# A change to a kernel

A Trainium2 kernel in Tile for eight cores. Each change is traced through the code before it is run; then its result is given, and at the end why.

## The inputs

From the reference program:

~~~python
kernel_name = 'mk_flamingo_gated_d1_seqx_r4_38a899'
~~~

The reference program's inputs, by name, type and shape, before any split over the cores:

~~~text
x: bfloat16 [8, 256, 256]
ctx_512: bfloat16 [8, 256, 128]
g_xattn: bfloat16 [1]
g_ffn: bfloat16 [1]
L0_xattn_Wq: bfloat16 [256, 256]
L0_xattn_bq: bfloat16 [256]
L0_xattn_Wk: bfloat16 [128, 256]
L0_xattn_bk: bfloat16 [256]
L0_xattn_Wv: bfloat16 [128, 256]
L0_xattn_bv: bfloat16 [256]
L0_xattn_Wo: bfloat16 [256, 256]
L0_xattn_bo: bfloat16 [256]
L0_ffn_w1: bfloat16 [8, 256, 704]
L0_ffn_w3: bfloat16 [8, 256, 704]
L0_ffn_w2: bfloat16 [8, 704, 256]
~~~

## The kernel

This version passes the check below.

~~~python
from concourse import bass, mybir
from concourse.libnrt import ArmIdentity, get_dma_mask_from_physical
BF = mybir.dt.bfloat16
F32 = mybir.dt.float32
ALU = mybir.AluOpType
ACT = mybir.ActivationFunctionType
AX = mybir.AxisListType
GROUPS = [list(range(8))]
EIGHT = ("core_a", "core_b", "hbm")
PLACE = {a.logical: a.pa for a in (ArmIdentity(k, n=128) for k in range(128))}
LIMIT = 78.0
F0 = (0, 384)
FN = (384, 320)
def split_mask(mask, n):
    engines = [k for k in range(16) if mask >> k & 1]
    return [sum(1 << k for k in engines[i::n]) for i in range(n)]
def input_shard_spec():
    return {
        "x": (EIGHT, None, None),
        "ctx_512": (EIGHT, None, None),
        "L0_ffn_w1": (EIGHT, None, None),
        "L0_ffn_w3": (EIGHT, None, None),
        "L0_ffn_w2": (EIGHT, None, None),
    }
def kernel(tc, ins, outs):
    nc = tc.nc
    with (
        tc.sbuf_pool(name="const", bufs=1) as cp,
        tc.sbuf_pool(name="work", bufs=2) as wp,
        tc.sbuf_pool(name="pt", bufs=8) as ptp,
        tc.psum_pool(name="ps_s", bufs=2) as pss,
        tc.psum_pool(name="ps_m", bufs=4) as psm,
    ):
        with tc.manual_schedule():
            body(tc, nc, ins, outs[0], cp, wp, ptp, pss, psm)
def body(tc, nc, ins, out, cp, wp, ptp, pss, psm):
    xcr = cp.tile([128, 2, 256], BF, name="xcr")
    x2r = cp.tile([128, 2, 256], BF, name="x2r")
    every = cp.tile([128, 2, 8, 256], BF, name="every")
    safe_all = cp.tile([16, 8, 4], BF, name="safe_all")
    xcr_x = cp.tile([128, 2, 256], BF, name="xcr_x")
    x2r_x = cp.tile([128, 2, 256], BF, name="x2r_x")
    every_x = cp.tile([128, 2, 8, 256], BF, name="every_x")
    brow = cp.tile([128, 2, 16, 32], BF, name="brow")
    nc.vector.memset(brow[:], 0.0)
    ones = cp.tile([128, 256], BF, name="ones")
    nc.vector.memset(ones[:], 1.0)
    zeros = cp.tile([128, 272], BF, name="zeros")
    nc.vector.memset(zeros[:], 0.0)
    wk_pad = cp.tile([128, 16, 32], BF, name="wk_pad")
    nc.vector.memset(wk_pad[:, :, 16:32], 0.0)
    wq_pad = cp.tile([128, 2, 16, 32], BF, name="wq_pad")
    nc.vector.memset(wq_pad[:, :, :, 16:32], 0.0)
    member = cp.tile([128, 4], BF, name="member")
    nc.vector.memset(member[:], 0.0)
    for j in range(4):
        nc.vector.memset(member[32 * j:32 * j + 32, j:j + 1], 1.0)
    bv_row = cp.tile([128, 256], BF, name="bv_row")
    nc.vector.memset(bv_row[:], 0.0)
    wo = cp.tile([128, 3, 256], BF, name="wo")
    nc.vector.memset(wo[:, 2, :], 0.0)
    v_aug = cp.tile([128, 2, 16, 17], BF, name="v_aug")
    nc.vector.memset(v_aug[:, :, :, 16:17], 1.0)
    x_sb = cp.tile([128, 2, 256], BF, name="x_sb")
    x_in = ins["x"][0, :, :].rearrange("(p t) d -> t p d", t=2)
    nc.sync.dma_start(out=x_sb[:, 0, :], in_=x_in[0])
    ctx_sb = cp.tile([128, 2, 128], BF, name="ctx_sb")
    nc.scalar.dma_start(out=ctx_sb[:], in_=ins["ctx_512"][0, :, :].rearrange("(p k) c -> p k c", k=2))
    wk_sb = cp.tile([128, 256], BF, name="wk_sb")
    nc.sync.dma_start(out=wk_sb[:], in_=ins["L0_xattn_Wk"][:, :])
    wq_sb = cp.tile([128, 2, 256], BF, name="wq_sb")
    nc.scalar.dma_start(out=wq_sb[:], in_=ins["L0_xattn_Wq"][:, :].rearrange("(k p) c -> p k c", p=128))
    nc.scalar.preload_act_table(ACT.Exp)
    nc.sync.dma_start(out=x_sb[:, 1, :], in_=x_in[1])
    wv_sb = cp.tile([128, 256], BF, name="wv_sb")
    nc.sync.dma_start(out=wv_sb[:], in_=ins["L0_xattn_Wv"][:, :])
    nc.sync.dma_start(out=bv_row[0:1, :], in_=ins["L0_xattn_bv"][:].unsqueeze(0))
    nc.sync.dma_start(out=wo[0:1, 2, :], in_=ins["L0_xattn_bo"][:].unsqueeze(0))
    nc.sync.dma_start(out=wo[:, 0:2, :], in_=ins["L0_xattn_Wo"][:, :].rearrange("(k p) o -> p k o", p=128))
    g_sb = cp.tile([128, 2], BF, name="g_sb")
    nc.sync.dma_start(out=g_sb[:, 0:1], in_=ins["g_xattn"][:].unsqueeze(0).partition_broadcast(128))
    nc.sync.dma_start(out=g_sb[:, 1:2], in_=ins["g_ffn"][:].unsqueeze(0).partition_broadcast(128))
    w1_sb = cp.tile([128, 2, 704], BF, name="w1_sb")
    w3_sb = cp.tile([128, 2, 704], BF, name="w3_sb")
    w2_sb = cp.tile([128, 6, 256], BF, name="w2_sb")
    nc.sync.dma_start(out=w1_sb[:], in_=ins["L0_ffn_w1"][0, :, :].rearrange("(k p) f -> p k f", p=128))
    nc.sync.dma_start(out=w3_sb[:], in_=ins["L0_ffn_w3"][0, :, :].rearrange("(k p) f -> p k f", p=128))
    nc.sync.dma_start(out=w2_sb[:, 0:5, :], in_=ins["L0_ffn_w2"][0, 0:640, :].rearrange("(k p) f -> p k f", p=128))
    nc.sync.dma_start(out=w2_sb[0:64, 5, :], in_=ins["L0_ffn_w2"][0, 640:704, :])
    mhalf = cp.tile([128, 1], F32, name="mhalf")
    nc.gpsimd.memset(mhalf[:], -0.5)
    for i, b in ((1, "L0_xattn_bk"), (0, "L0_xattn_bq")):
        nc.gpsimd.dma_start(out=brow[0:1, i, :, 0:16], in_=ins[b][:].unsqueeze(0).rearrange("o (h i) -> o h i", i=16))
    ident = cp.tile([128, 128], BF, name="ident")
    nc.gpsimd.affine_select(
        out=ident[:], in_=ones[:, 0:128], compare_op=ALU.is_equal, fill=0.0, base=0,
        pattern=[[-1, 128]], channel_multiplier=1,
    )
    tg = cp.tile([128, 2], F32, name="tg")
    warm = psm.tile([128, 256], F32, name="warm", tag="m")
    def warm_up(n):
        for _ in range(n):
            nc.tensor.matmul(warm[:], lhsT=ones[:, 0:128], rhs=ones[:], start=True, stop=True)
    def turn(src, dst, evac):
        n = src.shape[1] // 128
        ps = psm.tile([128, n, 128], BF, name="ps_t", tag="m")
        for k in range(n):
            nc.tensor.transpose(ps[:, k, :], src[:, k * 128:(k + 1) * 128], ident[:])
        evac(out=dst, in_=ps[:])
    def rstd(var, name, eps=1e-5):
        rs = wp.tile([128, 1], F32, name=name)
        nc.gpsimd.tensor_scalar(out=rs[:], in0=var, scalar1=eps, scalar2=None, op0=ALU.add)
        nc.gpsimd.tensor_tensor(out=rs[:], in0=rs[:], in1=mhalf[:], op=ALU.pow)
        return rs
    ctxT = cp.tile([128, 2, 128], BF, name="ctxT")
    kT = cp.tile([128, 4, 256], BF, name="kT")
    km = cp.tile([128, 4], F32, name="km")
    km4 = cp.tile([128, 4, 4], BF, name="km4")
    qTs = [cp.tile([128, 4, 128], BF, name=f"qT{t}") for t in range(2)]
    safes = [cp.tile([128, 1], F32, name=f"safe{g}") for g in range(4)]
    mvs = [cp.tile([128, 2], F32, name=f"mv{t}") for t in range(2)]
    xnTs = [cp.tile([128, 2, 128], BF, name=f"xnT{t}") for t in range(2)]
    wk_l = wk_pad[:].rearrange("p h i -> p (h i)")
    wq_l = wq_pad[:].rearrange("p k h i -> p k (h i)")
    b_l = brow[:].rearrange("p b h i -> p b (h i)")
    V, A = nc.vector.tensor_copy, nc.scalar.copy
    def stats(t):
        st = wp.tile([128, 6], F32, name="st")
        nc.vector.bn_stats(out=st[:], in_=x_sb[:, t, :])
        nc.vector.bn_aggr(out=mvs[t][:], in_=st[:])
        return rstd(mvs[t][:, 1:2], "rs")
    def normed(t, rs):
        xn = wp.tile([128, 256], BF, name="xn")
        nc.vector.tensor_scalar(out=xn[:], in0=x_sb[:, t, :], scalar1=mvs[t][:, 0:1], scalar2=rs[:], op0=ALU.subtract, op1=ALU.mult)
        return xn
    def bias(ps, b, c, n):
        nc.tensor.matmul(ps, lhsT=b_l[:, b, c * 128:(c + 1) * 128], rhs=ones[:, 0:n], start=True, stop=False)
    def idle(ps, n):
        for _ in range(n):
            nc.tensor.matmul(ps, lhsT=zeros[:, 0:128], rhs=ones[:, 0:ps.shape[1]], start=False, stop=False)
    def key(ps, c):
        nc.tensor.matmul(ps, lhsT=wk_l[:, c * 128:(c + 1) * 128], rhs=ctxT[:], start=False, stop=True)
    def query(ps, t, c):
        for k in range(2):
            nc.tensor.matmul(ps, lhsT=wq_l[:, k, c * 128:(c + 1) * 128], rhs=xnTs[t][:, k, :], start=False, stop=(k == 1))
    def bound_keys(c, n):
        nc.vector.tensor_reduce(out=km[:, c:c + n], in_=kT[:, c:c + n, :], axis=AX.X, op=ALU.max, apply_absolute_value=True)
        nc.gpsimd.tensor_tensor(
            out=km4[:, c:c + n, :], in0=km[:, c:c + n].unsqueeze(2).to_broadcast([128, n, 4]),
            in1=member[:].unsqueeze(1).to_broadcast([128, n, 4]), op=ALU.mult,
        )
    def largest(qm, src):
        nc.vector.tensor_reduce(out=qm, in_=src, axis=AX.X, op=ALU.max, apply_absolute_value=True)
    def bound(c2, qm, b_ps):
        pr = wp.tile([128, 2, 4], BF, name="pr")
        nc.vector.tensor_tensor(
            out=pr[:], in0=km4[:, 2 * c2:2 * c2 + 2, :], in1=qm[:].unsqueeze(2).to_broadcast([128, 2, 4]), op=ALU.mult,
        )
        nc.tensor.matmul(b_ps, lhsT=ones[:, 0:128], rhs=pr[:].rearrange("p c j -> p (c j)"), start=True, stop=True)
    def judge(g, b_ps, limit):
        ok = wp.tile([128, 8], F32, name="ok")
        nc.vector.tensor_scalar(
            out=ok[:], in0=b_ps, scalar1=limit, scalar2=None, op0=ALU.is_le, op1=ALU.min, accum_out=safes[g][:],
        )
    def queries(t, c2, extra=0):
        ps = psm.tile([128, 264], F32, name="q_ps", tag="m")
        for cc in range(2):
            q = ps[:, cc * 128:cc * 128 + 128]
            bias(q, 0, c2 * 2 + cc, 128)
            idle(q, extra)
            query(q, t, c2 * 2 + cc)
        return ps
    def largest_queries(ps):
        qm = wp.tile([128, 2], F32, name="qm")
        largest(qm[:], ps[:, 0:256].rearrange("p (c q) -> p c q", c=2))
        return qm
    def judge_queries(t, c2, ps):
        judge(2 * t + c2, ps[:, 256:264], 4.0 * LIMIT)
    def judge_queries(t, c2, ps):
        judge(2 * t + c2, ps[:, 256:264], 4.0 * LIMIT)
    def keep_queries(t, c2, ps, scale=1.0):
        nc.vector.tensor_scalar(
            out=qTs[t][:, c2 * 2:c2 * 2 + 2, :], in0=ps[:, 0:256].rearrange("p (c q) -> p c q", c=2),
            scalar1=scale, scalar2=0.25, op0=ALU.mult, op1=ALU.mult,
        )
    def values(extra=0):
        ps = psm.tile([128, 2, 256], F32, name="ps_v", tag="m")
        for k in range(2):
            nc.tensor.matmul(ps[:, k, :], lhsT=ctxT[:, k, :], rhs=wv_sb[:], start=True, stop=False)
            idle(ps[:, k, :], extra)
            nc.tensor.matmul(ps[:, k, :], lhsT=ones[:, 0:128], rhs=bv_row[:], start=False, stop=True)
        return ps
    def keep_values(ps):
        nc.vector.tensor_copy(out=v_aug[:, :, :, 0:16], in_=ps[:].rearrange("p k (h i) -> p k h i", i=16))
    pts = {}
    o_pss = {}
    ys = {}
    oTs = {}
    rls = {}
    def scores_in(n, shift=None):
        t, c2, jp = n // 4, n // 2 % 2, n % 2
        s_ps = pss.tile([128, 2, 2, 2, 128], F32, name="s_ps", tag="s")
        if shift is not None:
            for jj in range(2):
                j = jp * 2 + jj
                for cc in range(2):
                    nc.tensor.matmul(
                        s_ps[:, jj, cc, :, :], lhsT=minus[32 * j:32 * j + 16, :],
                        rhs=shift[32 * j:32 * j + 16, c2 * 2 + cc, :].unsqueeze(1).to_broadcast([16, 2, 128]),
                        start=(cc == 0), stop=False,
                    )
        for cc in range(2):
            for kc in range(2):
                for jj in range(2):
                    j, c = jp * 2 + jj, c2 * 2 + cc
                    nc.tensor.matmul(
                        s_ps[:, jj, cc, kc, :],
                        lhsT=kT[32 * j:32 * j + 16, c, kc * 128:(kc + 1) * 128],
                        rhs=qTs[t][32 * j:32 * j + 16, c, :],
                        start=(shift is None), stop=(shift is None or (cc == 1 and kc == 1)),
                    )
        return s_ps
    def scores_out(n, s_ps, shift=None):
        t, c2 = n // 4, n // 2 % 2
        pt = ptp.tile([128, 2, 2, 2, 128], BF, name="pt")
        if n < 6 and shift is None:
            nc.scalar.activation(out=pt[:], in_=s_ps[:], func=ACT.Exp, scale=safes[n // 2][:])
        else:
            nc.scalar.activation(out=pt[:], in_=s_ps[:], func=ACT.Exp)
        pts[n] = pt
    def scores(n, shift=None):
        scores_out(n, scores_in(n, shift), shift)
    def weighted(n, extra=0):
        t, c2, jp = n // 4, n // 2 % 2, n % 2
        if n % 4 == 0:
            o_pss[t] = psm.tile([128, 16, 17], F32, name="o_ps", tag="m")
        o_ps = o_pss[t]
        hs = slice(c2 * 8, c2 * 8 + 8)
        if jp == 0:
            nc.tensor.matmul(o_ps[:, hs, :], lhsT=zeros[:, 0:128], rhs=zeros[:, 0:136], start=True, stop=False)
        for _ in range(extra):
            nc.tensor.matmul(o_ps[:, hs, :], lhsT=zeros[:, 0:128], rhs=zeros[:, 0:136], start=False, stop=False)
        for jj in range(2):
            for cc in range(2):
                h = (c2 * 2 + cc) * 4 + jp * 2 + jj
                for kc in range(2):
                    nc.tensor.matmul(
                        o_ps[:, h, :], lhsT=pts[n][:, jj, cc, kc, :], rhs=v_aug[:, kc, h, :],
                        start=False, stop=(jp == 1 and jj == 1 and cc == 1 and kc == 1),
                    )
    def normalise(t, c2):
        hs = slice(c2 * 8, c2 * 8 + 8)
        o_ps = o_pss[t]
        if c2 == 0:
            oTs[t] = wp.tile([128, 2, 128], BF, name="oT")
            rls[t] = wp.tile([128, 16], F32, name="rl")
        rl = rls[t]
        nc.vector.reciprocal(out=rl[:, hs], in_=o_ps[:, hs, 16])
        on = wp.tile([128, 8, 16], BF, name="on")
        nc.vector.tensor_tensor(out=on[:], in0=o_ps[:, hs, 0:16], in1=rl[:, hs].unsqueeze(2).to_broadcast([128, 8, 16]), op=ALU.mult)
        turn(on[:].rearrange("p h i -> p (h i)"), oTs[t][:, c2:c2 + 1, :], V)
    def project_bias(t):
        ys[t] = psm.tile([128, 256], F32, name="y_ps", tag="m")
        nc.tensor.matmul(ys[t][:], lhsT=ones[:, 0:128], rhs=wo[:, 2, :], start=True, stop=False)
    def project(t, c2):
        nc.tensor.matmul(ys[t][:], lhsT=oTs[t][:, c2, :], rhs=wo[:, c2, :], start=False, stop=(c2 == 1))
    def send_x2(t, xc_to, x2_to, sems):
        x2 = wp.tile([128, 256], BF, name="x2")
        total = wp.tile([128, 1], F32, name="total")
        nc.vector.scalar_tensor_tensor(
            out=x2[:], in0=ys[t][:], scalar=tg[:, 0:1], in1=x_sb[:, t, :], op0=ALU.mult, op1=ALU.add, accum_out=total[:],
        )
        xc = wp.tile([128, 256], BF, name="xc")
        nc.vector.tensor_scalar(out=xc[:], in0=x2[:], scalar1=256.0, scalar2=total[:], op0=ALU.mult, op1=ALU.subtract)
        a = cc_.remote_dma_broadcast_einops(xc_to[:, t, :], xc[:], remote_sem=sems[0], rearrange="R (S i) d -> S (R i) d")
        b = cc_.remote_dma_broadcast_einops(x2_to[:, t, :], x2[:], remote_sem=sems[1], rearrange="R (S i) d -> S (R i) d")
        return a, b
    hs_sb = [cp.tile([128, 768], BF, name=f"h{t}") for t in range(2)]
    def ffn_in(xc, evac):
        sq = wp.tile([128, 256], BF, name="sq")
        var = wp.tile([128, 1], F32, name="var")
        nc.scalar.activation(out=sq[:], in_=xc, func=ACT.Square, scale=1.0 / 16.0, accum_out=var[:])
        rs = rstd(var[:], "rsf", 65536e-5)
        xT = wp.tile([128, 2, 128], BF, name="xTf")
        turn(xc, xT[:], evac)
        return rs, xT
    def gate(rs):
        scal = wp.tile([128, 1], F32, name="scal")
        nc.gpsimd.tensor_tensor(out=scal[:], in0=rs[:], in1=tg[:, 1:2], op=ALU.mult)
        return scal
    def ffn_up(w, xT, q):
        f0, n = F0[q], FN[q]
        if q == 0:
            p = pss.tile([128, 1024], F32, name="gu_ps", tag="s")
        else:
            p = psm.tile([128, 512], F32, name="gu_ps", tag="m")
        for k in range(2):
            nc.tensor.matmul(p[:, 0:n], lhsT=xT[:, k, :], rhs=w[:, k, f0:f0 + n], start=(k == 0), stop=(k == 1))
        return p
    def ffn_act(t, q, rs, g_ps, u_ps):
        f0, n = F0[q], FN[q]
        sg = wp.tile([128, 384], BF, name="sg")
        nc.scalar.activation(out=sg[:, 0:n], in_=g_ps[:, 0:n], func=ACT.Silu, scale=rs[:])
        nc.vector.tensor_tensor(out=hs_sb[t][:, f0:f0 + n], in0=sg[:, 0:n], in1=u_ps[:, 0:n], op=ALU.mult)
    def ffn_turn(t, q, hT, evac):
        turn(hs_sb[t][:, q * 384:(q + 1) * 384], hT[:, q * 3:q * 3 + 3, :], evac)
    def ffn_down(f_ps, hT, q):
        for f in range(q * 3, q * 3 + 3):
            nc.tensor.matmul(f_ps[:], lhsT=hT[:, f, :], rhs=w2_sb[:, f, :], start=(f == 0), stop=(f == 5))
    def ffn_out(x2, f_ps, scal):
        res = wp.tile([128, 256], BF, name="res")
        nc.vector.scalar_tensor_tensor(out=res[:], in0=f_ps[:], scalar=scal[:], in1=x2, op0=ALU.mult, op1=ALU.add)
        return res
    out_t = out[:, :, :].rearrange("b (p t) d -> t p b d", t=2)
    def send_home(t, res, sems):
        for arm in tc.SwitchCoreId([mybir.EngineType.Pool, mybir.EngineType.SP], n=128):
            me = arm.logical % 8
            first = arm.logical - me
            home = PLACE[first]
            assert all(PLACE[first + r].die_id == home.die_id for r in range(4))
            sem = sems[0] if me < 4 else sems[-1]
            cc_.remote_dma_fused([
                bass.RemoteDMATransfer(
                    dma_engine_mask=mask,
                    srcs=[res[b * 16:(b + 1) * 16, :]],
                    dsts=[bass.Dst(every[me * 16:(me + 1) * 16, t, b, :], rid=arm.pa.rid, pnc=home.pnc, write_sem=sem.sem)],
                )
                for b, mask in enumerate(split_mask(get_dma_mask_from_physical(arm.pa.phys, home.phys), 8))
            ])
            if me == 0:
                n = len(sems)
                for i in range(n):
                    lo, hi = i * 8 // n, (i + 1) * 8 // n
                    cc_.wait_inc(sems[i], sum(
                        get_dma_mask_from_physical(PLACE[first + r].phys, home.phys).bit_count() for r in range(lo, hi)
                    ), acquire=[every[lo * 16:hi * 16, t, :, :]])
                    nc.sync.dma_start(out=out_t[t][lo * 16:hi * 16], in_=every[lo * 16:hi * 16, t, :, :])
    warm_up(8)
    bn0 = wp.tile([128, 6], F32, name="bn")
    nc.vector.bn_stats(out=bn0[:], in_=x_sb[:, 0, :])
    nc.vector.bn_aggr(out=mvs[0][:], in_=bn0[:])
    rs0 = rstd(mvs[0][:, 1:2], "rs")
    turn(ctx_sb[:].rearrange("p k c -> p (k c)"), ctxT[:], A)
    nc.vector.tensor_copy(out=wk_pad[:, :, 0:16], in_=wk_sb[:].rearrange("p (h i) -> p h i", i=16))
    k0 = [pss.tile([128, 1024], F32, name="k0_ps", tag="s") for c in range(2)]
    for c in range(2):
        bias(k0[c][:, 0:256], 1, c, 256)
    for c in range(2):
        key(k0[c][:, 0:256], c)
        nc.scalar.copy(out=kT[:, c, :], in_=k0[c][:, 0:256])
    nc.vector.tensor_copy(out=wq_pad[:, :, :, 0:16], in_=wq_sb[:].rearrange("p k (h i) -> p k h i", i=16))
    xn0 = normed(0, rs0)
    bn1 = wp.tile([128, 6], F32, name="bn")
    nc.vector.bn_stats(out=bn1[:], in_=x_sb[:, 1, :])
    nc.vector.bn_aggr(out=mvs[1][:], in_=bn1[:])
    rs1 = rstd(mvs[1][:, 1:2], "rs")
    turn(xn0[:], xnTs[0][:], V)
    q00 = [psm.tile([128, 136], F32, name="q00_ps", tag="m") for c in range(2)]
    for c in range(2):
        bias(q00[c][:, 0:128], 0, c, 128)
    for c in range(2):
        query(q00[c][:, 0:128], 0, c)
    bound_keys(0, 2)
    qm00 = wp.tile([128, 2], F32, name="qm")
    for c in range(2):
        nc.scalar.mul(out=qTs[0][:, c, :], in_=q00[c][:, 0:128], mul=0.25)
        largest(qm00[:, c:c + 1], qTs[0][:, c, :])
    with tc.collective(replica_groups=GROUPS, shared_outs=[xcr[:], x2r[:], every[:], safe_all[:], xcr_x[:], x2r_x[:], every_x[:]], sems=14) as cc_:
        k1 = psm.tile([128, 2, 256], F32, name="k1_ps", tag="m")
        for c in range(2):
            bias(k1[:, c, :], 1, c + 2, 256)
            key(k1[:, c, :], c + 2)
        nc.scalar.copy(out=kT[:, 2:4, :], in_=k1[:])
        s0 = scores_in(0)
        q01 = queries(0, 1)
        bound(0, qm00, q00[1][:, 128:136])
        judge(0, q00[1][:, 128:136], LIMIT)
        scores_out(0, s0)
        qm01 = largest_queries(q01)
        bound_keys(2, 2)
        scores(1)
        keep_queries(0, 1, q01)
        v_ps = values(1)
        bound(1, qm01, q01[:, 256:264])
        xn1 = normed(1, rs1)
        judge_queries(0, 1, q01)
        turn(xn1[:], xnTs[1][:], V)
        keep_values(v_ps)
        scores(2)
        q10 = queries(1, 0, 2)
        keep_queries(1, 0, q10)
        qm10 = largest_queries(q10)
        scores(3)
        q11 = queries(1, 1, 2)
        bound(0, qm10, q10[:, 256:264])
        judge_queries(1, 0, q10)
        qm11 = largest_queries(q11)
        weighted(0, 4)
        scores(4)
        bound(1, qm11, q11[:, 256:264])
        judge_queries(1, 1, q11)
        keep_queries(1, 1, q11, safes[3][:])
        weighted(1, 4)
        nc.gpsimd.memset(w2_sb[64:128, 5, :], 0.0)
        safe4 = cp.tile([128, 4], BF, name="safe4")
        for g in range(4):
            nc.gpsimd.tensor_copy(out=safe4[:, g:g + 1], in_=safes[g][:])
        isafe = cc_.remote_dma_broadcast_einops(safe_all[:], safe4[0:16, :], remote_sem=cc_.sems[7], repeat="R p f -> S p R f")
        weighted(2, 4)
        nc.scalar.activation(out=tg[:], in_=g_sb[:], func=ACT.Tanh)
        scores(5)
        for t in range(2):
            nc.gpsimd.memset(hs_sb[t][:, 704:768], 0.0)
        weighted(3, 4)
        project_bias(0)
        normalise(0, 0)
        project(0, 0)
        scores(6)
        normalise(0, 1)
        weighted(4, 4)
        project(0, 1)
        scores(7)
        ia, ib = send_x2(0, xcr, x2r, cc_.sems[0:2])
        weighted(5, 4)
        project_bias(1)
        normalise(1, 0)
        weighted(6, 4)
        project(1, 0)
        weighted(7)
        nc.scalar.preload_act_table(ACT.Silu)
        cc_.wait_inc(cc_.sems[7], isafe, acquire=[safe_all[:]])
        cc_.wait_inc(cc_.sems[0], ia, acquire=[xcr[:, 0, :]])
        normalise(1, 1)
        rsA, xTA = ffn_in(xcr[:, 0, :], A)
        project(1, 1)
        ja, jb = send_x2(1, xcr, x2r, cc_.sems[2:4])
        gA0 = ffn_up(w1_sb, xTA, 0)
        uA0 = ffn_up(w3_sb, xTA, 0)
        gA1 = ffn_up(w1_sb, xTA, 1)
        uA1 = ffn_up(w3_sb, xTA, 1)
        scalA = gate(rsA)
        cc_.wait_inc(cc_.sems[1], ib, acquire=[x2r[:, 0, :]])
        unsafe = cp.tile([1, 1], mybir.dt.int32, name="unsafe")
        least = cp.tile([1, 1], F32, name="least")
        nc.vector.tensor_reduce(out=least[:], in_=safe_all[0:1, :, :].rearrange("p r f -> p (r f)"), axis=AX.X, op=ALU.min)
        nc.vector.tensor_scalar(out=unsafe[:], in0=least[:], scalar1=0.5, scalar2=None, op0=ALU.is_lt)
        ffn_act(0, 0, rsA, gA0, uA0)
        ffn_act(0, 1, rsA, gA1, uA1)
        cc_.wait_inc(cc_.sems[2], ja, acquire=[xcr[:, 1, :]])
        rsB, xTB = ffn_in(xcr[:, 1, :], V)
        hTA = wp.tile([128, 6, 128], BF, name="hT")
        ffn_turn(0, 0, hTA, A)
        ffn_turn(0, 1, hTA, V)
        gB0 = ffn_up(w1_sb, xTB, 0)
        uB0 = ffn_up(w3_sb, xTB, 0)
        gB1 = ffn_up(w1_sb, xTB, 1)
        fA = psm.tile([128, 256], F32, name="f_ps", tag="m")
        ffn_down(fA, hTA, 0)
        uB1 = ffn_up(w3_sb, xTB, 1)
        scalB = gate(rsB)
        ffn_act(1, 0, rsB, gB0, uB0)
        ffn_act(1, 1, rsB, gB1, uB1)
        hTB = wp.tile([128, 6, 128], BF, name="hT")
        ffn_turn(1, 0, hTB, A)
        ffn_down(fA, hTA, 1)
        ffn_turn(1, 1, hTB, V)
        resA = ffn_out(x2r[:, 0, :], fA, scalA)
        send_home(0, resA, [cc_.sems[4]])
        fB = psm.tile([128, 256], F32, name="f_ps", tag="m")
        ffn_down(fB, hTB, 0)
        ffn_down(fB, hTB, 1)
        cc_.wait_inc(cc_.sems[3], jb, acquire=[x2r[:, 1, :]])
        resB = ffn_out(x2r[:, 1, :], fB, scalB)
        send_home(1, resB, [cc_.sems[5], cc_.sems[6]])
        _, (flag,) = nc.values_load_multi_w_load_instructions(
            unsafe[:],
            engines=[mybir.EngineType.PE, mybir.EngineType.Activation, mybir.EngineType.DVE, mybir.EngineType.Pool, mybir.EngineType.SP],
            min_val=0, max_val=1,
        )
        with tc.If(flag > 0):
            minus = cp.tile([128, 128], BF, name="minus")
            nc.vector.memset(minus[:], -1.0)
            incs = []
            for t in range(2):
                mrep = wp.tile([128, 2, 2, 2, 2, 32], BF, name="mrep")
                nc.vector.memset(mrep[:], 0.0)
                for c2 in range(2):
                    for jp in range(2):
                        s_ps = pss.tile([128, 2, 2, 256], F32, name="sq_ps", tag="s")
                        for jj in range(2):
                            j = jp * 2 + jj
                            for cc in range(2):
                                nc.tensor.matmul(
                                    s_ps[:, jj, cc, :], lhsT=qTs[t][32 * j:32 * j + 16, c2 * 2 + cc, :],
                                    rhs=kT[32 * j:32 * j + 16, c2 * 2 + cc, :], start=True, stop=True,
                                )
                        m = wp.tile([128, 2, 2], F32, name="m")
                        nc.vector.tensor_reduce(out=m[:], in_=s_ps[:], axis=AX.X, op=ALU.max)
                        for cc in range(2):
                            nc.vector.tensor_scalar(
                                out=mrep[:, c2, cc, jp, :, 0:16], in0=m[:, :, cc].unsqueeze(2).to_broadcast([128, 2, 16]),
                                scalar1=1.0 / 16.0, scalar2=None, op0=ALU.mult,
                            )
                mT = wp.tile([128, 4, 128], BF, name="mT")
                turn(mrep[:].rearrange("p a b c d i -> p (a b c d i)"), mT[:], V)
                for n in range(4 * t, 4 * t + 4):
                    scores(n, mT)
                    weighted(n)
                project_bias(t)
                for c2 in range(2):
                    normalise(t, c2)
                    project(t, c2)
                incs.append(send_x2(t, xcr_x, x2r_x, cc_.sems[8 + 2 * t:10 + 2 * t]))
            for t in range(2):
                for k, r in enumerate((xcr_x, x2r_x)):
                    cc_.wait_inc(cc_.sems[8 + 2 * t + k], incs[t][k], acquire=[r[:, t, :]])
                rs, xT = ffn_in(xcr_x[:, t, :], V)
                scal = gate(rs)
                hT = wp.tile([128, 6, 128], BF, name="hT")
                f_ps = psm.tile([128, 256], F32, name="f_ps", tag="m")
                for q in range(2):
                    g_ps, u_ps = ffn_up(w1_sb, xT, q), ffn_up(w3_sb, xT, q)
                    ffn_act(t, q, rs, g_ps, u_ps)
                    ffn_turn(t, q, hT, V)
                for q in range(2):
                    ffn_down(f_ps, hT, q)
                res = ffn_out(x2r_x[:, t, :], f_ps, scal)
                inc = cc_.remote_dma_broadcast_einops(
                    every_x[:, t, :, :], res[:], remote_sem=cc_.sems[12 + t], repeat="R (b i) d -> S (R i) b d", sizes={"b": 8},
                )
                cc_.wait_inc(cc_.sems[12 + t], inc, acquire=[every_x[:, t, :, :]])
                nc.scalar.dma_start(out=out_t[t], in_=every_x[:, t, :, :])
~~~

## The check

Each version is built for the chip and then run in the instruction-level simulator with its race detector on. The run must end, and the outputs must be finite and agree with the reference within bounds. A version can fail by a data race, a semaphore race, a deadlock, NaN or inf, wrong values, a read of memory that it has not written, or a refusal by the build. The simulator fills memory that was never written with NaN and refuses most reads of bytes that still belong to an earlier tile. Tile gives a tile its slot at its first write; tiles of one tag take their slots in the order in which the code first writes them, while other ready work may be reordered; a deadlock over slots is found when the kernel is built. The race detector takes semaphore waits and drains, with what follows from them, as order. Queue order serves between TensorE's matmuls and transposes, except in the row-tile case below; on another engine it does not order a compute instruction's write after an earlier compute instruction's read, whatever the distance. It also counts as data races, when nothing orders them, two engines on one PSUM bank and 32-partition quadrant, reads included; two matmuls from different row tiles of one tiling mode into one bank and quadrant; and two Pool instructions in which different Q7 cores both read or both write the same 16 partitions, the cores being counted from each operand's start partition. A wait on an engine's compute instruction covers its earlier compute instructions. Most reads of SBUF or PSUM bytes last written under another tensor's name are refused, padding included.

## Change 1, to the kernel above

~~~diff
--- before.py
+++ after.py
@@ -101,12 +101,15 @@
     def warm_up(n):
         for _ in range(n):
             nc.tensor.matmul(warm[:], lhsT=ones[:, 0:128], rhs=ones[:], start=True, stop=True)
-    def turn(src, dst, evac):
+    def turn(src, dst, evac, wide=False):
         n = src.shape[1] // 128
-        ps = psm.tile([128, n, 128], BF, name="ps_t", tag="m")
+        if wide:
+            ps = pss.tile([128, 2048], BF, name="ps_t", tag="s")[:, 0:n * 128].rearrange("p (k c) -> p k c", k=n)
+        else:
+            ps = psm.tile([128, n, 128], BF, name="ps_t", tag="m")
         for k in range(n):
             nc.tensor.transpose(ps[:, k, :], src[:, k * 128:(k + 1) * 128], ident[:])
-        evac(out=dst, in_=ps[:])
+        evac(out=dst, in_=ps[:, :, :])
     def rstd(var, name, eps=1e-5):
         rs = wp.tile([128, 1], F32, name=name)
         nc.gpsimd.tensor_scalar(out=rs[:], in0=var, scalar1=eps, scalar2=None, op0=ALU.add)
@@ -230,10 +233,12 @@
         pts[n] = pt
     def scores(n, shift=None):
         scores_out(n, scores_in(n, shift), shift)
+    def open_sum(t):
+        o_pss[t] = psm.tile([128, 16, 17], F32, name="o_ps", tag="m")
     def weighted(n, extra=0):
         t, c2, jp = n // 4, n // 2 % 2, n % 2
-        if n % 4 == 0:
-            o_pss[t] = psm.tile([128, 16, 17], F32, name="o_ps", tag="m")
+        if t not in o_pss:
+            open_sum(t)
         o_ps = o_pss[t]
         hs = slice(c2 * 8, c2 * 8 + 8)
         if jp == 0:
@@ -248,7 +253,7 @@
                         o_ps[:, h, :], lhsT=pts[n][:, jj, cc, kc, :], rhs=v_aug[:, kc, h, :],
                         start=False, stop=(jp == 1 and jj == 1 and cc == 1 and kc == 1),
                     )
-    def normalise(t, c2):
+    def normalise(t, c2, wide=False):
         hs = slice(c2 * 8, c2 * 8 + 8)
         o_ps = o_pss[t]
         if c2 == 0:
@@ -258,7 +263,7 @@
         nc.vector.reciprocal(out=rl[:, hs], in_=o_ps[:, hs, 16])
         on = wp.tile([128, 8, 16], BF, name="on")
         nc.vector.tensor_tensor(out=on[:], in0=o_ps[:, hs, 0:16], in1=rl[:, hs].unsqueeze(2).to_broadcast([128, 8, 16]), op=ALU.mult)
-        turn(on[:].rearrange("p h i -> p (h i)"), oTs[t][:, c2:c2 + 1, :], V)
+        turn(on[:].rearrange("p h i -> p (h i)"), oTs[t][:, c2:c2 + 1, :], V, wide)
     def project_bias(t):
         ys[t] = psm.tile([128, 256], F32, name="y_ps", tag="m")
         nc.tensor.matmul(ys[t][:], lhsT=ones[:, 0:128], rhs=wo[:, 2, :], start=True, stop=False)
@@ -371,6 +376,7 @@
             bias(k1[:, c, :], 1, c + 2, 256)
             key(k1[:, c, :], c + 2)
         nc.scalar.copy(out=kT[:, 2:4, :], in_=k1[:])
+        nc.scalar.activation(out=tg[:], in_=g_sb[:], func=ACT.Tanh)
         s0 = scores_in(0)
         q01 = queries(0, 1)
         bound(0, qm00, q00[1][:, 128:136])
@@ -381,22 +387,27 @@
         scores(1)
         keep_queries(0, 1, q01)
         v_ps = values(1)
+        s2 = scores_in(2)
         bound(1, qm01, q01[:, 256:264])
         xn1 = normed(1, rs1)
         judge_queries(0, 1, q01)
+        scores_out(2, s2)
         turn(xn1[:], xnTs[1][:], V)
         keep_values(v_ps)
-        scores(2)
-        q10 = queries(1, 0, 2)
+        scores(3)
+        q10 = queries(1, 0)
         keep_queries(1, 0, q10)
         qm10 = largest_queries(q10)
-        scores(3)
-        q11 = queries(1, 1, 2)
+        q11 = queries(1, 1)
+        s4 = scores_in(4)
         bound(0, qm10, q10[:, 256:264])
         judge_queries(1, 0, q10)
+        scores_out(4, s4)
         qm11 = largest_queries(q11)
+        open_sum(0)
+        open_sum(1)
         weighted(0, 4)
-        scores(4)
+        scores(5)
         bound(1, qm11, q11[:, 256:264])
         judge_queries(1, 1, q11)
         keep_queries(1, 1, q11, safes[3][:])
@@ -406,31 +417,29 @@
         for g in range(4):
             nc.gpsimd.tensor_copy(out=safe4[:, g:g + 1], in_=safes[g][:])
         isafe = cc_.remote_dma_broadcast_einops(safe_all[:], safe4[0:16, :], remote_sem=cc_.sems[7], repeat="R p f -> S p R f")
-        weighted(2, 4)
-        nc.scalar.activation(out=tg[:], in_=g_sb[:], func=ACT.Tanh)
-        scores(5)
+        weighted(2, 3)
+        scores(6)
         for t in range(2):
             nc.gpsimd.memset(hs_sb[t][:, 704:768], 0.0)
-        weighted(3, 4)
+        weighted(3, 3)
+        scores(7)
+        normalise(0, 0)
+        weighted(4, 4)
+        normalise(0, 1)
+        weighted(5, 3)
         project_bias(0)
-        normalise(0, 0)
         project(0, 0)
-        scores(6)
-        normalise(0, 1)
-        weighted(4, 4)
         project(0, 1)
-        scores(7)
         ia, ib = send_x2(0, xcr, x2r, cc_.sems[0:2])
-        weighted(5, 4)
-        project_bias(1)
-        normalise(1, 0)
-        weighted(6, 4)
-        project(1, 0)
+        weighted(6, 3)
+        normalise(1, 0, True)
         weighted(7)
         nc.scalar.preload_act_table(ACT.Silu)
         cc_.wait_inc(cc_.sems[7], isafe, acquire=[safe_all[:]])
         cc_.wait_inc(cc_.sems[0], ia, acquire=[xcr[:, 0, :]])
-        normalise(1, 1)
+        normalise(1, 1, True)
+        project_bias(1)
+        project(1, 0)
         rsA, xTA = ffn_in(xcr[:, 0, :], A)
         project(1, 1)
         ja, jb = send_x2(1, xcr, x2r, cc_.sems[2:4])
@@ -503,6 +512,7 @@
                             )
                 mT = wp.tile([128, 4, 128], BF, name="mT")
                 turn(mrep[:].rearrange("p a b c d i -> p (a b c d i)"), mT[:], V)
+                open_sum(t)
                 for n in range(4 * t, 4 * t + 4):
                     scores(n, mT)
                     weighted(n)
~~~

### Trace

1. Hunks in diff order.
   - `turn` gains `wide`, which takes `pss.tile([128, 2048], BF, ..., tag="s")`, sliced and rearranged, in place of a tag "m" tile. The evacuation reads `ps[:, :, :]`.
   - `open_sum(t)` creates `o_pss[t]`. `weighted` calls it only when `t not in o_pss`.
   - `normalise` passes `wide` to `turn`.
   - The Tanh that writes `tg` moves to just after the `kT[:, 2:4, :]` copy.
   - Scores 2 and 4 are split into `scores_in` and `scores_out`; scores 3, 5, 6 and 7 move earlier; the idle counts of `queries(1, ...)` fall to 0.
   - `open_sum(0)` and `open_sum(1)` are called before `weighted(0, 4)`.
   - The tail reorders `normalise`, `weighted`, `project_bias` and `project`. `normalise(1, *)` is wide, and `project_bias(1)` and `project(1, 0)` come later.
   - The `If` branch calls `open_sum(t)` for each t.

2. The wide tile. 2048 bf16 elements are 4096 bytes per partition, which equals `s_ps` at 2*2*2*128 fp32 = 4096. The "s" slots stay at two banks each: 2 x 2 banks plus 4 "m" banks is 8. With n = 1 the view is columns 0:128, or 256 bytes, inside the first bank. `ps[:, 0, :]` is [128, 128] bf16, the input's dtype, which a transpose writes uncast. The Trainium skill's PSUM page says a 2-byte transpose writes pairs as words: unit step, run 128 (even), word-aligned start, so each element lands in place. VectorE then reads exactly those 256 bytes and nothing unwritten. The destination `oTs[t][:, c2:c2 + 1, :]` is [128, 1, 128], the same shape as the view.

3. Slots of tag "s", by first write, as far as uA0: k0[0], k0[1], s0, s1, s2, s3, s4, s5, s6, s7, wide(1,0), wide(1,1), gA0, uA0.
   - First trip: s0 needs a k0 slot, and both k0 tiles are copied to `kT` earlier.
   - Middle trip: s2 is written by `s2 = scores_in(2)` with s0 and s1 already read by their Exp. No other "s" tile is written before `scores_out(2, s2)`. s4 likewise: `scores_out(4, s4)` precedes `scores(5)`.
   - Last trip: wide(1,0) follows `scores(6)` and `scores(7)`, whose activations precede it. gA0 needs wide(1,0) evacuated, and that `V` copy is earlier.
   No first write needs a release that lies later in the code.

4. Slots of tag "m". Does opening two sums early hold two of four banks? A slot is given at the first write, so o1 takes one at `weighted(4, 4)`. Order: warm, ps_t(ctx), ps_t(xn0), q00[0], q00[1], k1, q01, v, ps_t(xn1), q10, q11, o0, ps_t(0,0), o1, ps_t(0,1), y0, y1, ps_t(xTA), gA1, uA1.
   - At q01: q00[0] ended with its copy and k1 ends with its copy, so q00[1] and q01 remain.
   - At v: q01 and v; q00[1] ended at `judge(0, ...)`.
   - At ps_t(xn1): v and perhaps q01, whose `judge_queries(0, 1, q01)` is earlier.
   - At o0: q11 and o0, since q10 was judged.
   - At ps_t(0,1): o0, o1 and ps_t. At y0: o1 and y0, since o0's last reader was `normalise(0, 1)`.
   - At y1: `send_x2(0, ...)` has consumed y0 and `normalise(1, 1, True)` has read o1.
   - At uA1: gA1 and uA1, with y1 read by the earlier `send_x2(1, ...)`.
   Four suffice at every point, even though o1 overlaps ps_t(0,1).

5. Data needed by the moved scores. `scores_in(2)` has t = 0, c2 = 1: it reads `kT[..., 2:4]` (copied after `k1`) and `qTs[0][:, 2:4]`, written by `keep_queries(0, 1, q01)` above it. `scores_out(2, s2)` scales by `safes[1]`, which `judge_queries(0, 1, q01)` writes one line earlier. `scores(3)` uses the same value. `scores_in(4)` reads `qTs[1][:, 0:2]` after `keep_queries(1, 0, q10)`; `scores_out(4, s4)` uses `safes[2]`, written by `judge_queries(1, 0, q10)` just before. `scores(5)` uses `safes[2]`. `scores(6)` and `scores(7)` have no scale and follow `keep_queries(1, 1, q11, safes[3][:])`. Had either output half come before its judge, `safes` would be unwritten; the printed order prevents that.

6. Row tiles. In `scores_in`, jj picks the bank (512 fp32 per jj) and j = jp*2+jj the row tile, so within one tile each bank has a single row tile. Reuse of a slot by another n, or by a wide transpose, waits for the Exp read that ends the old tile, so no two different row tiles meet there.

7. Accumulation in o1. `normalise(1, 0, True)` now sits between `weighted(6, 3)` and `weighted(7)`. Could `weighted(6)` spoil columns 0:136? Its zero matmul has `start=True` on heads 8..15. The PSUM page states that such a matmul clears bits over the bank, not data; heads 0..7 were completed by `weighted(5, 3)` and get no later matmul. VectorE reads `o_ps[:, 0:8, :]` only. The second group is still open then, but only on heads 8..15, which this read does not touch.
   Bank collision: that read and the `weighted(7)` writes are on one tile in one bank. Tile orders same-bank accesses of two engines within a tensor, disjoint columns included. The order is weighted(6), read, weighted(7), which has no cycle: `normalise` does not need `weighted(7)`. The bits of heads 8..15, set by `weighted(6)`, survive, because the wide transpose clears bits only in its own "s" bank.

8. Could the o0 order fail? `normalise(0, 0)` follows `weighted(3, 3)`, with all of t = 0 summed. `normalise(0, 1)` comes after `weighted(4, 4)`, which writes o1 only. `project_bias(0)` then opens y0 with `start=True`, and both `project` calls finish it before `send_x2(0, ...)`. For t = 1, `project_bias(1)` now precedes `project(1, 0)` and `project(1, 1)`, with the latter stopping the group. The `turn` inside `ffn_in` between them clears bits in its own bank, not y1's.

9. Work tiles. `on` runs (0,0), (0,1), (1,0), (1,1) over two slots, each read by its own transpose before reuse. `oT` and `rl` have one tile per t. `qm` and `pr` keep the order of 0, 1, 2, 3, each consumed before its slot comes round. `pt` has eight slots for n = 0..7.

10. Tanh. Its input `g_sb` is filled by two DMAs traced earlier, columns 0 and 1 across 128 partitions. `tg` is written once, before `send_x2` and `gate`. Exp and tanh share a set by the ScalarE page, and table loading is not a value matter here. No reader of `tg` lost its producer.

11. The `If` branch. `o_pss` already holds 0 and 1, so, likely, `weighted(0)` would otherwise write the released main-path sum. `open_sum(t)` replaces it before `scores(4 * t, mT)`, and n = 4t..4t+3 use the new one. Its normalise calls keep `wide=False`; up to its `send_x2` the "m" slots are mT's ps_t, o, y and one ps_t.

12. Waits. `sems[7]` and `sems[0]` are still waited after `isafe` and `ia` are issued, and the counts do not change. `send_x2(1, ...)` came after these waits before too, and no core's t = 0 send needs another core's t = 1 send. Pool instructions keep their relative order, so no new Pool neighbours arise.

13. Weighing. No fault was found. The riskiest access is the `normalise(1, 0, True)` read of o1 between two matmul batches in its bank. Same-tensor bank tracking and the disjoint columns `hs = slice(c2 * 8, c2 * 8 + 8)` close it. What remains is an unseen builder rule about reading beside an open group. The forecast is a pass.

Verdict before the run: it passes the check (chance of passing: 88 in 100).

### Result

The version passed the check.

## Why change 1 passed

A near version read memory that it had not written, or went out of bounds:

~~~text
concourse.bass_interp.WorkerFailure: Worker process crashed during simulation: 1 (exit code 1), 2 (exit code 1), 3 (exit code 1), 4 (exit code 1), 5 (exit code 1), 6 (exit code 1), 7 (exit code 1), 8 (exit code 1)
Worker 1 raised RuntimeError: Attempt to read data for sbuf tensor safe1_180 (id: 41) accessed memory that's uninitialized
(The other workers' errors are in this exception's `raised`, and on stderr.)
~~~

From that version to this one:

~~~diff
--- before.py
+++ after.py
@@ -388,8 +388,9 @@
         keep_queries(0, 1, q01)
         v_ps = values(1)
-        scores(2)
+        s2 = scores_in(2)
         bound(1, qm01, q01[:, 256:264])
         xn1 = normed(1, rs1)
         judge_queries(0, 1, q01)
+        scores_out(2, s2)
         turn(xn1[:], xnTs[1][:], V)
         keep_values(v_ps)
~~~

Scores 2 and 3 are scaled by `safes[1]`: `scores_out` passes `scale=safes[n // 2][:]` for n below 6. That tile has one writer, `judge` with g = 1, reached through `judge_queries(0, 1, q01)`. The place most easily broken is therefore the Exp of n = 2, now issued ahead of the turn of `xn1`.

This version issues only the matmuls early, as `s2 = scores_in(2)`, and puts `scores_out(2, s2)` after the judge line. In the near version `scores(2)` stood whole before `bound(1, qm01, q01[:, 256:264])` and the judge. Its Exp then read `safe1` before any instruction had written it, and the simulator stopped with "sbuf tensor safe1_180 ... uninitialized".

The deciding rule comes from the code and the check: Tile records dependencies as instructions are traced, so a read traced ahead of the only write has no producer to wait for, and the check refuses unwritten memory. n = 4 has the same shape with `safes[2]`: `scores_out(4, s4)` follows `judge_queries(1, 0, q10)`. Scores 6 and 7 take no scale. In the kernel before the change, `scores(2)` stood after the judge, which protected it.

The trace in hindsight. The forecast was right. Step 5 decided it: it names `safes[1]`, its writer one line above, and the unwritten read that another order would cause. Step 4 counts one tile too many in "At ps_t(0,1): o0, o1 and ps_t": the last reads of o0 are the two in `normalise(0, 1)` that come before this transpose and that it depends on, so only o1 and ps_t remain. "Four suffice at every point" holds either way. Its list of first writes stops at uA1; the main-path lines after that are unchanged. Step 11's "`weighted(0)` would otherwise write the released main-path sum" rests on the printed `if t not in o_pss`; it names the right sum, but "released" is wrong: a tile's release depends on all its accessors, so that write would keep the sum in its slot. The pass settles step 13's doubt about the VectorE read beside an open group, for the check only; a chip run was not run.

To carry over. When a score step is split or moved earlier, find the single writer of each per-partition scale its activation reads, and check that the writer is traced above the activation.
